# A change to a kernel

A Trainium2 kernel in raw Bass. Each change is traced through the code before it is run; then its result is given, and at the end why.

## The inputs

From the reference program:

~~~python
kernel_name = 'mk_adaln_d1_jaxref_r4_ac8eb7'
~~~

The reference program's inputs, by name, type and shape:

~~~text
L0_attn_input_tensor: float32 [8, 1024, 256]
L0_attn_Wx: float32 [512, 256]
L0_attn_Wz: float32 [512, 256]
L0_attn_conv_w: float32 [512, 1, 4]
L0_attn_conv_b: float32 [512]
L0_attn_Wb: float32 [512, 512]
L0_attn_Wc: float32 [512, 512]
L0_attn_Wdt: float32 [8, 512]
L0_attn_b_dt: float32 [8]
L0_attn_log_a: float32 [8]
L0_attn_d_param: float32 [8]
L0_attn_gn_w: float32 [512]
L0_attn_gn_b: float32 [512]
L0_attn_Wout: float32 [256, 512]
L0_ffn_attention_mask: float32 [4, 1, 1024, 1024]
L0_ffn_position_ids: int32 [4, 1024]
L0_ffn_router_w: float32 [256, 1]
L0_ffn_router_b: float32 [1]
L0_ffn_wq: float32 [256, 256]
L0_ffn_wk: float32 [256, 256]
L0_ffn_wv: float32 [256, 256]
L0_ffn_wo: float32 [256, 256]
L0_ffn_w1: float32 [256, 1024]
L0_ffn_w2: float32 [1024, 256]
L0_ffn_ln1: float32 [256]
L0_ffn_ln2: float32 [256]
L0_c: float32 [8, 256]
L0_wmod: float32 [256, 1536]
~~~

## The kernel

This version passes the check below. Parts that the changes do not touch are left out, as marked.

~~~python
from contextlib import ExitStack
import concourse.bass as bass
from concourse import mybir
from concourse.alu_op_type import AluOpType as ALU
F32 = mybir.dt.float32
BF16 = mybir.dt.bfloat16
I32 = mybir.dt.int32
U32 = mybir.dt.uint32
ACT = mybir.ActivationFunctionType
AX = mybir.AxisListType
P = 128
NB, L, D = 8, 1024, 256
MB = 4
INNER, HEADS, STATE, TAPS = 512, 8, 64, 4
T = L // P
KD, KC = D // P, INNER // P
HALF = L // 2
NG = 4
ROWS = 3 * NG
# ... lines 20 to 24 left out
MASKED = -1e30
ROPE_BASE = 10000.0
PI = 3.141592653589793
# ... lines 28 to 34 stand in the diff
def at(sem, b, k):
    return b * PER_BATCH[id(sem)] + k
def later(b):
    return not isinstance(b, int) or b > 0
# ... lines 39 to 48 left out
class Ring:
    def __init__(self, banks, filled, drained, short=0):
        self.banks, self.filled, self.drained, self.short = banks, filled, drained, short
    def bank(self, q):
        return self.banks[q % 4]
# ... lines 54 to 57 left out
    def read(self, b, q):
        return self.drained[q % 4], at(self.drained[q % 4], b, self.slot(b, q) // 4 + 1)
    def prev(self, b, q):
        return self.drained[q % 4], at(self.drained[q % 4], b, self.slot(b, q) // 4)
def adaln_block(nc, x, wxT, wzT, wbT, wcT, wdtT, woT, cols, bdt, loga, mask, pos, rw, rb,
                wqkv, wo, w1, w2, lncols, cT, wmod, out):
    ctx = ExitStack()
# ... lines 65 to 70 stand in the diff
        def chunk(c):
            return slice((c % 4) * P, (c % 4) * P + P)
        def sig(name, per=1):
            sem = ctx.enter_context(nc.semaphore(name))
            PER_BATCH[id(sem)] = per
            return sem
# ... lines 77 to 90 left out
        bdt_s = sb("bdt_s", [P, 1])
        arow = sb("arow", [P, HEADS])
        rw_s = sb("rw_s", [P, D])
        rb_s = sb("rb_s", [P, 1])
        ident = sb("ident", [P, P])
        identb = sb("identb", [P, P], BF16)
        causal = sb("causal", [P, 4, P], BF16)
# ... lines 98 to 102 left out
        ones4 = sb("ones4", [P, KC, T])
        spare = sb("spare", [P, 4])
# ... lines 105 to 110 stand in the diff
        invf = sb("invf", [P, 2, HD // 2])
        phase = sb("phase", [P, 2, 2, HD // 2])
# ... lines 113 to 118 left out
        xT = sb("xT", [P, KC, L])
        zs = sb("zs", [P, KC, L])
        BT = sb("BT", [P, 2, KC, HALF])
        CT = sb("CT", [P, 2, KC, HALF])
        EC = sb("EC", [P, KC * L])
        Lw = sb("Lw", [P, L], BF16)
# ... lines 125 to 130 left out
        Sst = sb("Sst", [P, KC, STATE])
        Sdc = sb("Sdc", [P, KC, STATE])
        Eg = sb("Eg", [P, 2 * HALF])
        Mt = sb("Mt", [P, 2, 2 * HALF])
        XB = sb("XB", [P, 2, 2, INNER])
# ... lines 136 to 165 left out
        R8 = xc[:, 0:2 * L].bitcast(BF16).rearrange("p (k n) -> p k n", k=NG)
        uq = xc[:, 2 * L:2 * L + 256]
        ut, ue, ul, dtt, da, lnd, dif, wx_ = (xc[:, 2304 + 64 * i:2368 + 64 * i] for i in range(8))
# ... lines 169 to 171 left out
        ECv = EC[:, :].rearrange("p (k n) -> p k n", k=KC)
        Rsrc = sb("Rsrc", [P, T, P], BF16)
# ... lines 174 to 184 left out
        for where, tiles in ((EC[:, 2048:4096].bitcast(BF16), range(0, 4)), (Mt[:, 1, :].bitcast(BF16), range(4, T))):
# ... lines 186 to 195 left out
        kT = EC[:, 3584:4096].rearrange("p (m n) -> p m n", m=4)
        wrow = Eg
# ... lines 198 to 203 stand in the diff
        xs, hs, hn, vza, vzb, x1s, hnT_, oT_ = (ftmp[:, i, :] for i in range(8))
        hnT = hnT_.rearrange("p (k n) -> p k n", k=KD)
        oT = oT_.rearrange("p (k n) -> p k n", k=KD)
        vz = ftmp[:, 3:5, :].rearrange("p a n -> p (a n)").rearrange("p (h n) -> p h n", h=FH)
        msel = Sst[:, 0:2, :].rearrange("p a n -> p (a n)")
        junk = oT_
        junkt = XB[:, 1, :, :].rearrange("p a b -> p (a b)")
        junkd = Mt[:, 0, 0:2 * D].rearrange("p (a n) -> p a n", a=2)
        mcin_s = sb("mcin_s", [P, KD, NB])
        mcin = mcin_s[:, :, :]
        wmod_s = xT[:, 0:3, :].rearrange("p k n -> p (k n)")[:, 0:KD * 6 * D].rearrange("p (k n) -> p k n", k=KD)
        mod8 = CT[0:NB, 1, :, :].rearrange("p a n -> p (a n)")[:, 0:6 * D]
        sgn8, abs8 = EC[0:NB, L:L + D], EC[0:NB, L + D:L + 2 * D]
        ps = [ctx.enter_context(nc.psum_tensor(f"ps{i}", [P, 512], F32)) for i in range(8)]
# ... lines 218 to 250 left out
        cd_filled = sig("cumdiff_filled", 2 * T)
        Eg_ready = sig("decay_ready", 2 * T)
        sc_filled = sig("scores_filled", 2 * T)
        Mt_ready = sig("masked_scores_ready", 2 * T)
# ... lines 255 to 260 stand in the diff
        y_ready = sig("y_ready", T)
        s_filled = sig("s_filled", T - 1)
        S_ready = sig("state_ready", T - 1)
        Sdc_ready = sig("state_decayed", T - 2)
# ... lines 265 to 313 left out
        proj = ring("proj", ps[0:4], 49, short=20)
        ffn = ring("ffn", ps[4:8], 26)
        J_Z, J_DT, J_UT, J_CUM, J_L, J_R, J_EC = 12, 28, 30, 32, 37, 38, 41
# ... lines 317 to 325 left out
        block = ctx.enter_context(nc.Block())
# ... lines 327 to 335 left out
        def _(sp):
            sp.dma_start(xin[:, 0:4, :], x[0, 0:HALF, :].rearrange("(t p) n -> p t n", p=P)).then_inc(xhead, 16)
# ... lines 338 to 340 left out
            sp.dma_start(xin[:, 4:T, :], x[0, HALF:L, :].rearrange("(t p) n -> p t n", p=P)).then_inc(x_loaded, 16)
            sp.dma_start(wx_s[:, :, :], kp(wxT)).then_inc(wxload, 16)
            sp.dma_start(wmod_s[:, :, 2 * D:], kp(wmod)[:, :, 2 * D:]).then_inc(mload2, 16)
            for dst, src in first_loads:
                sp.dma_start(dst, src).then_inc(wload, 16)
            for dst, src in mixer_loads:
                sp.dma_start(dst, src).then_inc(wload2, 16)
            for dst, src in ffn_loads:
                sp.dma_start(dst, src).then_inc(fload, 16)
# ... lines 350 to 367 left out
            def stores(b):
                for j in range(4):
                    rows = slice(2 * j, 2 * j + 2)
                    sp.wait_ge(x1_ready, at(x1_ready, b, j + 1))
                    sp.dma_start(x1_d[2 * j * P:2 * (j + 1) * P, :].rearrange("(t p) n -> p t n", p=P),
                                 xr[:, rows, :]).then_inc(x1_stored, 16)
                for j in range(4):
                    rows = slice(2 * j, 2 * j + 2)
                    sp.wait_ge(base_ready, at(base_ready, b, j + 1))
                    sp.dma_start(out[bass.ds(b * L + 2 * j * P, 2 * P), :].rearrange("(t p) n -> p t n", p=P),
                                 h2[:, rows, :]).then_inc(base_stored[j], 16)
# ... lines 379 to 392 left out
        def _(pool):
            g = nc.gpsimd
            n = [0]
            def link(ins):
                ins.then_inc(setup_pool, 1)
                n[0] += 1
                pool.wait_ge(setup_pool, n[0])
# ... lines 400 to 422 left out
            link(g.memset(halfmean[0:64, 0:64], 1.0 / STATE))
            link(g.memset(halfmean[64:128, 64:128], 1.0 / STATE))
# ... lines 425 to 433 left out
            link(g.memset(above[:, :], 0.0))
            link(g.memset(ones4[:, :, :], 1.0))
# ... lines 436 to 441 stand in the diff
            halves = spread[:, :].rearrange("p (s n) -> p s n", s=2)
            link(g.memset(spread[:, :], 1.0))
            link(g.affine_select(out=halves, in_=halves, compare_op=ALU.is_ge, fill=0.0, base=-ROWS,
                                 pattern=[[-64, 2], [0, 64]], channel_multiplier=1))
            link(g.affine_select(out=halves, in_=halves, compare_op=ALU.is_ge, fill=0.0, base=2 * ROWS - 1,
                                 pattern=[[64, 2], [0, 64]], channel_multiplier=-1))
            for src, value, first in ((Lsrc, 1.0, ROWS), (Rsrc, -1.0, 0)):
# ... lines 449 to 458 stand in the diff
            link(g.memset(phase[:, 0, 1, :], 0.25))
            link(g.memset(phase[:, 1, 1, :], PI / 2))
            link(g.memset(boff[:, :], 0.0))
            assert n[0] == SP_ALL, n[0]
            def carry(b, half):
                pool.wait_ge(*proj.read(b, J_EC + 4 * half + 3))
                pool.wait_ge(*proj.read(b, J_BC[half][7]))
                g.tensor_tensor(dec[:, :, 4 * half:4 * half + 4],
                                ECv[:, :, half * HALF + P - 1:(half + 1) * HALF:P],
                                ones4[:, :, 0:4], ALU.mult).then_inc(dec_ready, 1)
                pool.wait_ge(dec_ready, at(dec_ready, b, half + 1))
            def carry_columns(b, half, ks):
                for k in ks:
                    s = ECv[:, k, half * HALF:(half + 1) * HALF]
                    g.tensor_tensor(s, s, CT[:, half, k, :], ALU.mult).then_inc(CE_ready, 1)
            def scaled(b, c):
                pool.wait_ge(xt_filled, at(xt_filled, b, c + 1))
# ... lines 476 to 554 left out
        def _(act):
# ... lines 556 to 563 left out
            def ln_apply(b, half):
                act.wait_ge(rstd_ready, at(rstd_ready, b, 3 * half + 3))
                for t in range(4 * half, 4 * half + 4):
                    a.activation(xin[:, t, :], xin[:, t, :], ACT.Identity, bias=mrs[:, t:t + 1],
                                 scale=rstd[:, t:t + 1]).then_inc(xn_ready, 1)
            def ln_rows(b, half):
                act.wait_ge(mc_ready, at(mc_ready, b, 1))
                for k in range(KD):
                    q = J_H[half][k]
                    act.wait_ge(*proj.full(b, q))
                    a.activation(hT[:, k, half * HALF:(half + 1) * HALF], proj.bank(q)[:, :], ACT.Identity,
                                 bias=mc[:, k:k + 1], scale=mc[:, 2 + k:3 + k]).then_inc(proj.drained[q % 4], 1)
# ... lines 576 to 582 left out
            def second_norm(b):
                for j in range(4):
                    act.wait_ge(mrsb_ready, at(mrsb_ready, b, j + 1))
                    for t in (2 * j, 2 * j + 1):
                        a.activation(h2[:, t, :], xr[:, t, :], ACT.Identity, bias=mrsb[:, t:t + 1],
                                     scale=rstdb[:, t:t + 1]).then_inc(hn2_ready, 1)
            def x_copies(b, tiles):
                for half, ms in tiles:
                    for m in ms:
# ... lines 592 to 596 left out
                        ins.then_inc(proj.drained[q % 4], 1)
            def last_tap(b, half):
                if later(b):
                    act.wait_ge(out_filled, at(out_filled, b - 1, 2 * half + 2))
                for m in range(KC):
                    act.wait_ge(*proj.read(b, J_X[half][m]))
                    o = TAPS - 1 + half * HALF
                    a.activation(xT[:, m, half * HALF:(half + 1) * HALF], xcv[:, m, o:o + HALF], ACT.Identity,
                                 bias=cols_s[:, m, 4:5], scale=cols_s[:, m, 3:4]).then_inc(tap_ready, 1)
# ... lines 606 to 610 left out
            def z_silu(b, half, pair):
                for m in (2 * pair, 2 * pair + 1):
                    q = z_job(b, half, m)
                    act.wait_ge(*proj.full(b, q))
                    a.activation(zs[:, m, half * HALF:(half + 1) * HALF], proj.bank(q)[:, :], ACT.Silu
                                 ).then_inc(proj.drained[q % 4], 1)
            def softplus(b):
                a.preload_act_table_set("natural_log_exp_and_others")
                act.wait_ge(u_ready, at(u_ready, b, 1))
                a.activation(ue, ue, ACT.Exp, scale=-1.0).then_inc(l_ready, 1)
# ... lines 621 to 624 left out
                a.activation(lnd, lnd, ACT.Ln).then_inc(lnd_ready, 1)
            def bc_copies(b, half, ms):
# ... lines 627 to 642 stand in the diff
                    q = J_EC + half * KC + k
                    act.wait_ge(*proj.full(b, q))
                    a.activation(ECv[:, k, half * HALF:(half + 1) * HALF], proj.bank(q)[:, :], ACT.Exp
                                 ).then_inc(proj.drained[q % 4], 1)
            def scan(b, last):
                def decay(c):
                    for s in range(2):
# ... lines 650 to 656 stand in the diff
                        act.wait_ge(so_ready, at(so_ready, b - 1, 1))
                    act.wait_ge(xt_filled, at(xt_filled, b, c + 1))
                    if c >= 2:
# ... lines 660 to 671 stand in the diff
                    ln_apply(b + 1, 1)
            def ffn_wrow(b):
                for j in range(2):
                    act.wait_ge(*ffn.full(b, F_WROW + j))
                    bank = ffn.bank(F_WROW + j)
                    ins = a.activation(wrow[:, j * HALF:(j + 1) * HALF], bank[:, :], ACT.Copy)
                    ins.then_inc(ffn.drained[(F_WROW + j) % 4], 1)
            def ffn_hnT(b):
                act.wait_ge(*ffn.full(b, F_HNT))
                bank = ffn.bank(F_HNT)
                ins = a.activation(hnT_, bank[:, 0:D], ACT.Copy)
                ins.then_inc(ffn.drained[F_HNT % 4], 1)
            def ffn_v(b):
# ... lines 685 to 690 left out
                ins.then_inc(ffn.drained[F_V % 4], 1)
# ... lines 692 to 694 left out
            def ffn_qT(b):
                for j, dst in ((F_QT, qT), (F_KT, kT)):
# ... lines 697 to 699 left out
                    ins.then_inc(ffn.drained[j % 4], 1)
# ... lines 701 to 706 left out
            def ffn_AT(b):
                for j in range(4):
# ... lines 709 to 712 left out
                    ins.then_inc(ffn.drained[(F_AT + j) % 4], 1)
            def ffn_oT(b):
                act.wait_ge(*ffn.full(b, F_AV))
                a.activation(oT_, ffn.bank(F_AV)[:, 0:D], ACT.Copy).then_inc(ffn.drained[F_AV % 4], 1)
            def ffn_hnbT(b):
# ... lines 718 to 720 left out
                ins.then_inc(ffn.drained[F_HNBT % 4], 1)
            def ffn_gelu(b):
                for j in range(2):
# ... lines 724 to 727 left out
                    ins.then_inc(ffn.drained[(F_W1 + j) % 4], 1)
            def batch(b, f, last=False):
# ... lines 730 to 738 left out
                if f is None:
                    act.wait_ge(wload, 16 * len(first_loads))
                    act.wait_ge(aload, 16)
                    a.activation(arow[:, :], arow[:, :], ACT.Exp).then_inc(setup_act, 1)
# ... lines 743 to 758 left out
                if f is None:
                    act.wait_ge(mod_stored, 16)
                    act.wait_ge(setup_pool, SP_ALL)
# ... lines 762 to 822 left out
        def _(dve):
            v = nc.vector
            n = [0]
            def link(ins):
                ins.then_inc(setup_dve, 1)
                n[0] += 1
                dve.wait_ge(setup_dve, n[0])
# ... lines 830 to 865 left out
            dve.wait_ge(setup_pool, SP_ALL)
# ... lines 867 to 883 left out
            def conv(b, half, m2):
                pair = (2 * m2, 2 * m2 + 1)
                for tap in range(TAPS - 1):
                    for m in pair:
                        dst = xT[:, m, half * HALF:(half + 1) * HALF]
                        if tap == 0:
                            dve.wait_ge(tap_ready, at(tap_ready, b, half * KC + m + 1))
                        ins = v.scalar_tensor_tensor(dst, xcv[:, m, half * HALF + tap:half * HALF + tap + HALF],
                                                     cols_s[:, m, tap:tap + 1], dst, ALU.mult, ALU.add)
                        if tap == TAPS - 2:
                            ins.then_inc(conv_ready, 1)
                        elif m == pair[1]:
                            chV(dve, b, ins)
            def conv_first_half(b):
                if later(b):
                    dve.wait_ge(out_filled, at(out_filled, b - 1, 4))
                    dve.wait_ge(cd_filled, at(cd_filled, b - 1, 2 * T))
                dve.wait_ge(*proj.read(b, J_X[1][3]))
                chV(dve, b, v.memset(xcv[:, :, 0:TAPS - 1], 0.0))
                conv(b, 0, 0)
# ... lines 904 to 916 stand in the diff
                dve.wait_ge(l_ready, at(l_ready, b, 2))
                chD(dve, b, v.scalar_tensor_tensor(dtt, ut, 0.0, ul, ALU.max, ALU.add))
                v.tensor_tensor(da.rearrange("p (c h) -> p c h", c=T), dtt.rearrange("p (c h) -> p c h", c=T),
                                arow[:, :].unsqueeze(1).broadcast_to([P, T, HEADS]), ALU.mult).then_inc(da_ready, 1)
                v.tensor_scalar(lnd, dtt, DT_FLOOR, None, ALU.max).then_inc(da_ready, 1)
            def decay_parts(b):
                dve.wait_ge(*proj.full(b, J_CUM))
                v.tensor_copy(ctv, proj.bank(J_CUM)[:, 0:P].rearrange("p (a n) -> p a n", a=2)
                              ).then_inc(proj.drained[J_CUM % 4], 1)
# ... lines 926 to 939 left out
            def left_rows(b):
                dve.wait_ge(*proj.full(b, J_L))
                v.tensor_copy(Lw[:, :], proj.bank(J_L)[:, :].bitcast(BF16)).then_inc(proj.drained[J_L % 4], 1)
# ... lines 943 to 947 left out
            def scan(b, last):
                def weigh(c):
                    if c == T - 1:
                        return
                    if c == 0:
                        if later(b):
# ... lines 954 to 957 left out
                    v.tensor_tensor(XB[:, c % 2, 1, :].rearrange("p (h n) -> p h n", h=HEADS),
                                    ps[7][:, :].rearrange("p (h n) -> p h n", h=HEADS),
                                    dw[:, c, :].unsqueeze(2).broadcast_to([P, HEADS, STATE]),
                                    ALU.mult).then_inc(Bw_ready, 1)
                def masked(c):
# ... lines 963 to 970 stand in the diff
                        dve.wait_ge(Sdc_ready, at(Sdc_ready, b, c))
                    src = ps[5][:, 0:HALF // 2].rearrange("p (k n) -> p k n", k=KC)
                    if c:
                        ins = v.tensor_tensor(Sst[:, :, :], src, Sdc[:, :, :], ALU.add)
                    else:
                        ins = v.tensor_copy(Sst[:, :, :], src)
                    ins.then_inc(S_ready, 1)
                def skip(c):
# ... lines 979 to 982 left out
                    for e in range(2):
                        s = xT[:, e::2, c * P:(c + 1) * P]
# ... lines 985 to 987 left out
                def y_stats(part, first, end):
                    dve.wait_ge(y_ready, at(y_ready, b, end))
                    for k in range(KC):
                        ins = v.bn_stats(yst[:, k, 6 * part:6 * part + 6], xT[:, k, first * P:end * P])
                    chS(dve, b, ins)
# ... lines 993 to 996 left out
                for c in range(T):
# ... lines 998 to 1000 left out
                    if c == 3 and not last:
                        mod_column(b + 1)
                        ln_stats(b + 1, (0, 1))
                    if c == 4 and not last:
                        ln_stats(b + 1, (2, 3))
                        ln_var(b + 1, 0)
                    if c == 5 and not last:
# ... lines 1008 to 1020 stand in the diff
                take_waits()
                for k in range(KC):
# ... lines 1023 to 1028 left out
                chG(dve, b, v.tensor_copy(pk[:, 2:4, :], ps[4][:, 0:2 * KC].rearrange("p (a n) -> p a n", a=2)))
# ... lines 1030 to 1100 left out
            def ffn_onehot(b):
# ... lines 1102 to 1104 left out
                v.tensor_tensor(rank[:, :], rank[:, :], ffn.bank(F_RANK)[:, 0:T], ALU.add
                                ).then_inc(ffn.drained[F_RANK % 4], 1)
# ... lines 1107 to 1110 left out
            def ffn_pick(b):
# ... lines 1112 to 1115 left out
                ins.then_inc(ffn.drained[F_IDX % 4], 1)
# ... lines 1117 to 1167 left out
            def ffn_maskT(b):
                for j in range(2):
                    dve.wait_ge(*ffn.full(b, F_MT + j))
                    v.tensor_copy(mT[:, 4 * j:4 * j + 4, :].rearrange("p t n -> p (t n)"), ffn.bank(F_MT + j)[:, :]
                                  ).then_inc(ffn.drained[(F_MT + j) % 4], 1)
            def ffn_rope(b):
# ... lines 1174 to 1176 left out
                ins.then_inc(ffn.drained[F_QK % 4], 1)
# ... lines 1178 to 1192 left out
                v.tensor_copy(msel, ffn.bank(F_MSEL)[:, 0:P]).then_inc(ffn.drained[F_MSEL % 4], 1)
            def ffn_scores(b):
                dve.wait_ge(*ffn.read(b, F_MSEL))
                for r in range(4):
# ... lines 1197 to 1199 left out
                    v.scalar_tensor_tensor(scr[:, h, 0:NSEL],
                                           ffn.bank(q)[:, :].rearrange("p (m n) -> p m n", m=4)[:, :, 0:NSEL],
                                           float(HD) ** -0.5, msel[:, 0:NSEL].unsqueeze(1).broadcast_to([P, 4, NSEL]),
                                           ALU.mult, ALU.add).then_inc(ffn.drained[q % 4], 1)
# ... lines 1204 to 1214 left out
            def ffn_x1(b):
# ... lines 1216 to 1219 left out
                ins.then_inc(ffn.drained[q % 4], 1)
# ... lines 1221 to 1226 left out
            def ffn_end(b):
# ... lines 1228 to 1231 left out
                ins.then_inc(ffn.drained[q % 4], 1)
# ... lines 1233 to 1293 left out
        def _(pe):
            t_ = nc.tensor
# ... lines 1296 to 1316 left out
            def ln_in(b, half):
                if later(b):
                    if half == 0:
                        pe.wait_ge(Eg_ready, at(Eg_ready, b - 1, 2 * T))
                    else:
                        pe.wait_ge(Mt_ready, at(Mt_ready, b - 1, 2 * T))
# ... lines 1323 to 1348 left out
            def dt_proj(b):
                pe.wait_ge(xT_ready, at(xT_ready, b, 8))
                pe.wait_ge(*proj.prev(b, J_DT))
                for k in range(KC):
                    for i in range(4):
                        ins = t_.matmul(proj.bank(J_DT)[32 * i:32 * i + 32, 0:256], wdt_s[:, k, :],
                                        xT[:, k, 256 * i:256 * (i + 1)], start=k == 0, stop=k == KC - 1)
                ins.then_inc(proj.filled[J_DT % 4], 1)
# ... lines 1357 to 1370 stand in the diff
                for m in ms:
                    project(b, J_BC[half][m], wb_s if m < KC else wc_s, m % KC, xT, KC, half, first=m == 0)
            def decay_rows(b):
                pe.wait_ge(lr_ready, at(lr_ready, b, 1))
                for q, src in ((J_L, Lsrc), (J_R, Rsrc)):
                    pe.wait_ge(*proj.prev(b, q))
                    bank = proj.bank(q)[:, :].bitcast(BF16)
                    for c in range(T):
                        ins = t_.transpose(bank[:, c * P:(c + 1) * P], src[:, c, :], identb[:, :])
                    ins.then_inc(proj.filled[q % 4], 1)
            def carry_rows(b, half):
                pe.wait_ge(*proj.read(b, J_R))
                for k in range(KC):
                    q = J_EC + half * KC + k
                    pe.wait_ge(*proj.prev(b, q))
                    t_.matmul(proj.bank(q)[:, :], spread[:, :], R8[:, k, half * HALF:(half + 1) * HALF],
                              start=True, stop=True).then_inc(proj.filled[q % 4], 1)
            def inter(b, c):
                if c or later(b):
                    pe.wait_ge(y_ready, at(y_ready, b, c))
                if c:
                    pe.wait_ge(S_ready, at(S_ready, b, c))
                    pe.wait_ge(CE_ready, at(CE_ready, b, 4 * (c // 4) + 4))
                    for k in range(KC):
                        for r in range(2):
                            q = slice(64 * r, 64 * r + 64)
                            hh = (r + k) % 2
# ... lines 1398 to 1420 stand in the diff
                            pe.wait_ge(Bw_ready, at(Bw_ready, b, c))
                        for k in range(KC):
                            ins = t_.transpose(ps[7][:, k * P:(k + 1) * P], BT[:, c // 4, k, chunk(c)],
# ... lines 1424 to 1452 stand in the diff
                    pe.wait_ge(Bw_ready, at(Bw_ready, b, c + 1))
                    pe.wait_ge(Xd_ready, at(Xd_ready, b, c + 1))
                    if c or later(b):
                        pe.wait_ge(S_ready, at(S_ready, b, c))
                    for k in range(KC):
                        for r in range(2):
                            hh = (r + k) % 2
                            o, x = k * P + 64 * r, k * P + 64 * hh
                            ins = t_.matmul(ps[5][64 * r:64 * r + 64, k * STATE:(k + 1) * STATE],
                                            XB[:, c % 2, 1, o:o + STATE], XB[:, c % 2, 0, x:x + STATE],
                                            start=True, stop=True)
                    ins.then_inc(s_filled, 1)
                for i in range(4):
# ... lines 1466 to 1475 stand in the diff
                turn(0)
# ... lines 1477 to 1487 stand in the diff
                t_.matmul(ps[4][:, 0:2 * KC], halfmean[:, :], pk[:, 0:2, :].rearrange("p a n -> p (a n)"),
                          start=True, stop=True).then_inc(pk_filled, 1)
            def out_(b):
                pe.wait_ge(wog_ready, at(wog_ready, b, 1))
                for j in range(4):
                    pe.wait_ge(gd_ready, at(gd_ready, b, 4 * (j // 2) + 4))
                    for i in range(2):
                        t = 2 * j + i
                        for k in range(KC):
                            ins = t_.matmul(ps[4 + j][:, i * D:(i + 1) * D], xT[:, k, t * P:(t + 1) * P],
# ... lines 1498 to 1613 left out
            def ffn_w1(b):
                pe.wait_ge(*ffn.read(b, F_HNBT))
                for j in range(2):
# ... lines 1617 to 1619 left out
                    for i in range(4):
                        f = 4 * j + i
                        for k in range(KD):
                            ins = t_.matmul(bank[:, i * P:(i + 1) * P], w1_s[:, k, f * P:(f + 1) * P], hnT[:, k, :],
                                            start=k == 0, stop=k == KD - 1)
                    ins.then_inc(ffn.filled[(F_W1 + j) % 4], 1)
            def ffn_w2(b):
# ... lines 1627 to 1630 left out
                for f in range(FT):
                    ins = t_.matmul(bank[:, 0:D], gT[:, f, :], w2_s[:, f, :], start=f == 0, stop=f == FT - 1)
                ins.then_inc(ffn.filled[F_W2 % 4], 1)
            def batch(b, f):
                if f is None:
# ... lines 1636 to 1643 stand in the diff
                if f is not None:
                    gn_stats(f)
# ... lines 1646 to 1660 left out
                if f is None:
                    pe.wait_ge(wload2, 16 * len(mixer_loads))
                    pe.wait_ge(setup_dve, SD_MIX)
                    pe.wait_ge(setup_pool, SP_ALL)
# ... lines 1665 to 1711 left out
            keep_busy(8, ps[3])
            mod_columns()
            keep_busy(6, ps[3])
            ln_in(0, 0)
            keep_busy(3, ps[3])
            batch(0, None)
            pe.wait_ge(fload, 16 * len(ffn_loads))
            pe.wait_ge(setup_dve, SD_ALL)
# ... lines 1720 to 1727 stand in the diff
            gn_stats(f)
            z_proj(f, 0, (3,))
# ... lines 1730 to 1766 left out
    columns = np.concatenate([
        arr("L0_attn_conv_w")[:, 0, :], arr("L0_attn_conv_b")[:, None],
        np.repeat(arr("L0_attn_d_param"), rep)[:, None], arr("L0_attn_gn_w")[:, None],
        arr("L0_attn_gn_b")[:, None]], axis=1)
# ... lines 1771 to 1795 left out
~~~

## The check

Each version is built for the chip and then run in the instruction-level simulator with its race detector on. The run must end, and the outputs must be finite and agree with the reference within bounds. A version can fail by a data race, a semaphore race, a deadlock, NaN or inf, wrong values, a read of memory that it has not written, or a refusal by the build. The simulator fills memory that was never written with NaN and refuses most reads of bytes that still belong to an earlier tile.

## Change 1, to the kernel above

~~~diff
--- before.py
+++ after.py
@@ -28,7 +28,7 @@
 ROUND = 12582912.0
 TWO_PI = (6.28125, 0.0019352436065673828, 6.35732715934e-08)
 SD_MOD, SD_MIX, SD_ALL = 11, 13, 17
-SP_ALL = 48
+SP_ALL = 47
 DT_FLOOR = 2.0 ** -60
 CHAINS = {"A": 4, "V": 9, "D": 7, "S": 3, "G": 20, "R": 45}
 PER_BATCH = {}
@@ -65,6 +65,13 @@
     with ctx:
         def sb(name, shape, dt=F32):
             return ctx.enter_context(nc.sbuf_tensor(name, shape, dt))
+        PAIR, LONG = 192, 128
+        def halves(ap):
+            return ap.rearrange("p k (a n) -> p k a n", a=2)
+        def by_pair(t):
+            return t[:, 0:2 * PAIR].rearrange("p (a n) -> p a n", a=2)
+        def half(e):
+            return slice(64 * e, 64 * e + 64)
         def y_tile(k, rows=slice(0, P)):
             o = (k % 2) * 2 * P + (k // 2) * P
             return ps[4 + k % 2][rows, o:o + P]
@@ -105,6 +112,8 @@
         negone = sb("negone", [P, T])
         mhalf = sb("mhalf", [P, T])
         upto = sb("upto", [P, P])
+        upto_x = sb("upto_x", [P, P])
+        uqx = sb("uqx", [P, 2 * P])
         headsel = sb("headsel", [P, NG])
         spread = sb("spread", [P, P], BF16)
         Lsrc = sb("Lsrc", [P, T, P], BF16)
@@ -198,6 +207,7 @@
         Pm = Mt[:, 0, :].rearrange("p (t n) -> p t n", t=T)
         Pmb = Mt[:, 0, :].bitcast(BF16).rearrange("p (t n a) -> p t n a", t=T, a=2)[:, :, :, 1]
         mrows = Mt[:, 1, :]
+        xsw = Mt[:, :, :].rearrange("p a (r n) -> p a r n", r=2)[:, :, :, 2 * PAIR:HALF]
         mT = XB[:, 0, :, :].rearrange("p a b -> p (a b)").rearrange("p (t n) -> p t n", t=T)
         gT = XB[:, 1, :, :].rearrange("p a b -> p (a b)").rearrange("p (t n) -> p t n", t=FT)
         ftmp = sb("ftmp", [P, 8, D])
@@ -255,6 +265,7 @@
         xt_filled = sig("xt_filled", T)
         bt_filled = sig("bt_filled", T - 1)
         Xd_ready = sig("Xd_ready", T)
+        swapped_ready = sig("swapped_tokens_ready", T)
         scaled_ready = sig("scaled_tokens_ready", T)
         Bw_ready = sig("Bw_ready", T - 1)
         y_filled = sig("y_filled", T)
@@ -436,6 +447,9 @@
             link(g.memset(upto[:, :], 1.0))
             link(g.affine_select(out=upto[:, :], in_=upto[:, :], compare_op=ALU.is_ge, fill=0.0,
                                  base=0, pattern=[[1, P]], channel_multiplier=-1))
+            link(g.tensor_copy(upto_x[:, :], upto[:, :]))
+            link(g.memset(upto_x[64:128, 0:64], 1.0))
+            link(g.memset(upto_x[0:64, 64:128], 0.0))
             link(g.memset(hsum, 0.0))
             link(g.affine_select(out=hsum, in_=hsum, compare_op=ALU.not_equal, fill=1.0, base=0,
                                  pattern=[[-1, NG], [-NG, 32]], channel_multiplier=1))
@@ -449,10 +463,6 @@
                 link(g.memset(src[:, :, :], 0.0))
                 for half in range(2):
                     link(g.memset(src[:, :, 64 * half + first:64 * half + first + ROWS], value))
-            for half in range(2):
-                block = slice(64 * half + 2 * ROWS, 64 * half + 2 * ROWS + NG)
-                link(g.memset(Lsrc[64:128, :, block], 1.0))
-                link(g.memset(Rsrc[0:64, :, block], MASKED))
             for i in range(HD // 2):
                 link(g.memset(invf[:, :, i:i + 1], 1.0 / ROPE_BASE ** (2.0 * i / HD)))
             link(g.memset(phase[:, :, 0, :], 0.0))
@@ -627,16 +637,29 @@
                 for m in ms:
                     q = J_BC[half][m]
                     act.wait_ge(*proj.full(b, q))
-                    a.activation((BT if m < KC else CT)[:, half, m % KC, :], proj.bank(q)[:, :], ACT.Copy
-                                 ).then_inc(proj.drained[q % 4], 1)
+                    if m < KC and m % 2:
+                        src = halves(proj.bank(q)[:, :].rearrange("p (c n) -> p c n", c=4))
+                        dst = halves(BT[:, half, m, :].rearrange("p (c n) -> p c n", c=4))
+                        for e in range(2):
+                            ins = a.activation(dst[:, :, e, :], src[:, :, 1 - e, :], ACT.Copy)
+                    else:
+                        ins = a.activation((BT if m < KC else CT)[:, half, m % KC, :], proj.bank(q)[:, :], ACT.Copy)
+                    ins.then_inc(proj.drained[q % 4], 1)
             def w_exp(b):
                 act.wait_ge(dif_ready, at(dif_ready, b, 1))
                 a.activation(wx_, dif, ACT.Exp).then_inc(wexp_ready, 1)
             def right_rows(b):
                 act.wait_ge(*proj.full(b, J_R))
                 bank = proj.bank(J_R)[:, :].bitcast(BF16)
+                src = halves(bank.rearrange("p (c n) -> p c n", c=T))
                 for k in range(NG):
-                    ins = a.activation(R8[:, k, :], bank, ACT.Copy, scale=headsel[:, k:k + 1])
+                    dst = halves(R8[:, k, :].rearrange("p (c n) -> p c n", c=T))
+                    if k % 2:
+                        for e in range(2):
+                            ins = a.activation(dst[:, :, e, :], src[:, :, 1 - e, :], ACT.Copy,
+                                               scale=headsel[:, k:k + 1])
+                    else:
+                        ins = a.activation(R8[:, k, :], bank, ACT.Copy, scale=headsel[:, k:k + 1])
                 ins.then_inc(proj.drained[J_R % 4], 1)
             def ec(b, half):
                 for k in range(KC):
@@ -650,7 +673,7 @@
                         act.wait_ge(cd_filled, at(cd_filled, b, 2 * c + s + 1))
                         if c or later(b):
                             act.wait_ge(Mt_ready, at(Mt_ready, b, 2 * (c - 1) + s + 1 if c else 0))
-                        a.activation(Eg[:, s * HALF:(s + 1) * HALF], ps[s][:, :], ACT.Exp
+                        a.activation(Eg[:, s * HALF:s * HALF + 2 * PAIR], ps[s][:, 0:2 * PAIR], ACT.Exp
                                      ).then_inc(Eg_ready, 1)
                 def tokens(c):
                     if c == 0 and later(b):
@@ -660,12 +683,26 @@
                         act.wait_ge(y_filled, at(y_filled, b, c - 1))
                         act.wait_ge(s_filled, at(s_filled, b, c - 1))
                     a.activation(XB[:, c % 2, 0, :], ps[6][:, :], ACT.Copy).then_inc(Xd_ready, 1)
+                def swap(c):
+                    if c >= 2:
+                        act.wait_ge(xt_filled, at(xt_filled, b, c - 1))
+                    elif later(b):
+                        act.wait_ge(xt_filled, at(xt_filled, b - 1, T))
+                    src = halves(xT[:, 1::2, c * P:(c + 1) * P])
+                    dst = halves(xsw[:, c % 2, :, :])
+                    for e in range(2):
+                        ins = a.activation(dst[:, :, e, :], src[:, :, 1 - e, :], ACT.Copy)
+                    ins.then_inc(swapped_ready, 1)
+                swap(0)
+                swap(1)
                 decay(0)
                 tokens(0)
                 for c in range(1, T):
                     if c == T - 1 and not last:
                         ln_apply(b + 1, 0)
                     tokens(c)
+                    if c < T - 1:
+                        swap(c + 1)
                     decay(c)
                 if not last:
                     ln_rows(b + 1, 0)
@@ -904,13 +941,22 @@
                 conv(b, 0, 1)
             def dt_rows(b):
                 dve.wait_ge(*proj.full(b, J_DT))
-                v.tensor_scalar(uq, proj.bank(J_DT)[:, 0:256], bdt_s[:, :], None, ALU.add
-                                ).then_inc(proj.drained[J_DT % 4], 1)
+                src = halves(proj.bank(J_DT)[:, 0:256].rearrange("p (i n) -> p i n", i=2))
+                dst = halves(uqx[:, :].rearrange("p (i n) -> p i n", i=2))
+                v.tensor_scalar(uq, proj.bank(J_DT)[:, 0:256], bdt_s[:, :], None, ALU.add)
+                for e in range(2):
+                    ins = v.tensor_scalar(dst[:, :, e, :], src[:, :, 1 - e, :], bdt_s[:, :], None, ALU.add)
+                ins.then_inc(proj.drained[J_DT % 4], 1)
             def dt_cols(b):
                 dve.wait_ge(*proj.full(b, J_UT))
-                src = proj.bank(J_UT)[:, 0:256].rearrange("p (t q r) -> p q t r", t=2, q=4)[:, :, :, 0:HEADS]
-                v.tensor_copy(ut.rearrange("p (q t h) -> p q t h", q=4, t=2), src
-                              ).then_inc(proj.drained[J_UT % 4], 1)
+                for e in range(2):
+                    for t in range(2):
+                        o = e * 2 * P + t * P
+                        src = proj.bank(J_UT)[:, o:o + P].rearrange("p (q r) -> p q r", q=4)[:, :, 0:HEADS]
+                        dst = ut.rearrange("p (q t h) -> p q t h", q=4, t=2)[:, :, t, :]
+                        ins = v.tensor_copy(dst.rearrange("p q (a e s) -> p q a e s", a=2, e=2)[:, :, :, e, :],
+                                            src.rearrange("p q (a e s) -> p q a e s", a=2, e=2)[:, :, :, e, :])
+                ins.then_inc(proj.drained[J_UT % 4], 1)
                 dve.wait_ge(*proj.read(b, J_UT))
                 v.scalar_tensor_tensor(ue, ut, -1.0, ut, ALU.mult, ALU.max).then_inc(u_ready, 1)
             def decay_steps(b):
@@ -963,8 +1009,9 @@
                     for s in range(2):
                         dve.wait_ge(sc_filled, at(sc_filled, b, 2 * c + s + 1))
                         dve.wait_ge(Eg_ready, at(Eg_ready, b, 2 * c + s + 1))
-                        v.tensor_tensor(Mt[:, c % 2, s * HALF:(s + 1) * HALF], ps[2 + s][:, :],
-                                        Eg[:, s * HALF:(s + 1) * HALF], ALU.mult).then_inc(Mt_ready, 1)
+                        o = s * HALF
+                        v.tensor_tensor(Mt[:, c % 2, o:o + 2 * PAIR], ps[2 + s][:, 0:2 * PAIR],
+                                        Eg[:, o:o + 2 * PAIR], ALU.mult).then_inc(Mt_ready, 1)
                 def state(c):
                     dve.wait_ge(s_filled, at(s_filled, b, c + 1))
                     if c:
@@ -1008,13 +1055,13 @@
                         ln_stats(b + 1, (4, 5, 6, 7))
                         ln_var(b + 1, 1)
                         chA.end()
-                    if c == 6:
-                        y_stats(0, 0, 4)
                     if c < T - 1:
                         state(c)
                     else:
                         y_stats(1, 4, 7)
                     skip(c)
+                    if c == 6:
+                        y_stats(0, 0, 4)
                 y_stats(2, 7, 8)
                 chS.end()
             def out_(b):
@@ -1357,14 +1404,19 @@
             def dt_cols(b):
                 pe.wait_ge(*proj.prev(b, J_UT))
                 pe.wait_ge(*proj.read(b, J_DT))
-                for i in range(2):
-                    ins = t_.transpose(proj.bank(J_UT)[:, i * P:(i + 1) * P], uq[:, i * P:(i + 1) * P], ident[:, :])
+                for e in range(2):
+                    for i in range(2):
+                        o = e * 2 * P + i * P
+                        ins = t_.transpose(proj.bank(J_UT)[:, o:o + P], (uqx if e else uq)[:, i * P:(i + 1) * P],
+                                           ident[:, :])
                 ins.then_inc(proj.filled[J_UT % 4], 1)
             def decay_sums(b):
                 pe.wait_ge(*proj.prev(b, J_CUM))
                 pe.wait_ge(da_ready, at(da_ready, b, 1))
                 bank = proj.bank(J_CUM)
-                t_.matmul(bank[:, 0:64], upto[:, :], da, start=True, stop=True)
+                for e, sums in enumerate((upto, upto_x)):
+                    t_.matmul(bank[:, 0:64].rearrange("p (c e s) -> p c e s", e=2, s=2)[:, :, e, :], sums[:, :],
+                              da.rearrange("p (c e s) -> p c e s", e=2, s=2)[:, :, e, :], start=True, stop=True)
                 t_.matmul(bank[:, 64:128], ones4[:, 0, 0:1].broadcast_to([P, P]), da, start=True, stop=True
                           ).then_inc(proj.filled[J_CUM % 4], 1)
             def bc_proj(b, half, ms):
@@ -1398,23 +1450,44 @@
                             t_.matmul(y_tile(k, slice(64 * hh, 64 * hh + 64)), Sst[q, k, :],
                                       ECv[q, k, c * P:(c + 1) * P], start=k < 2, stop=True,
                                       skip_group_check=k >= 2)
-            def intra(b, c):
+            def intra_long(b, c):
                 pe.wait_ge(Xd_ready, at(Xd_ready, b, c + 1))
                 pe.wait_ge(Mt_ready, at(Mt_ready, b, 2 * c + 2))
                 for h in range(HEADS):
                     k, hh = h // 2, h % 2
-                    r = (hh + k) % 2
-                    ins = t_.matmul(y_tile(k, slice(64 * hh, 64 * hh + 64)),
-                                    XB[:, c % 2, 0, h * STATE:(h + 1) * STATE],
-                                    Mt[:, c % 2, r * HALF + k * P:r * HALF + (k + 1) * P],
-                                    start=c == 0, stop=True, skip_group_check=c > 0)
+                    rows, o = half(k % 2), (hh + k) % 2 * HALF + k // 2 * PAIR
+                    t_.matmul(y_tile(k, half(hh)), XB[rows, c % 2, 0, h * STATE:(h + 1) * STATE],
+                              Mt[rows, c % 2, o:o + LONG], start=c == 0 and k < 2, stop=True,
+                              skip_group_check=c > 0 or k >= 2)
+            def intra_short(b, c):
+                for h in range(HEADS):
+                    k, hh = h // 2, h % 2
+                    rows, o = half(1 - k % 2), (hh + k) % 2 * HALF + k // 2 * PAIR
+                    ins = t_.matmul(y_tile(k, half(hh))[:, 64:128], XB[rows, c % 2, 0, h * STATE:(h + 1) * STATE],
+                                    Mt[rows, c % 2, o + LONG:o + PAIR], start=False, stop=True,
+                                    skip_group_check=True)
                 ins.then_inc(y_filled, 1)
+            def settle():
+                for r in range(2):
+                    for d in range(2):
+                        t_.matmul(ps[6 + r][half(d), 0:256].rearrange("p (a n) -> p a n", a=4),
+                                  identb[half(r), half(r)], causal[half(r), :, half(r)], start=True, stop=True)
+            def last_output(b):
+                inter(b, T - 1)
+                pe.wait_ge(Xd_ready, at(Xd_ready, b, T))
+                pe.wait_ge(Bw_ready, at(Bw_ready, b, T - 1))
+                settle()
+                intra_long(b, T - 1)
+                settle()
+                intra_short(b, T - 1)
             def scan(b, last):
                 def turn(c):
                     if c or later(b):
                         pe.wait_ge(Xd_ready, at(Xd_ready, b, c))
+                    pe.wait_ge(swapped_ready, at(swapped_ready, b, c + 1))
                     for k in range(KC):
-                        ins = t_.transpose(ps[6][:, k * P:(k + 1) * P], xT[:, k, c * P:(c + 1) * P], ident[:, :])
+                        ins = t_.transpose(ps[6][:, k * P:(k + 1) * P], xsw[:, c % 2, k // 2, :] if k % 2 else xT[:, k, c * P:(c + 1) * P],
+                                           ident[:, :])
                     ins.then_inc(xt_filled, 1)
                     if c < T - 1:
                         if c or later(b):
@@ -1424,29 +1497,40 @@
                                                ident[:, :])
                         ins.then_inc(bt_filled, 1)
                 def cumdiff(c):
-                    for s in range(2):
+                    for r in range(2):
                         if c or later(b):
-                            pe.wait_ge(Eg_ready, at(Eg_ready, b, 2 * (c - 1) + s + 1 if c else 0))
-                        r = slice(64 * s, 64 * s + 64)
-                        for d in (slice(0, 64), slice(64, 128)):
-                            t_.matmul(ps[s][d, :], Lw[r, c * P + d.start:c * P + d.stop],
-                                      R8[r, :, c * P:(c + 1) * P], start=True, stop=False)
-                    for s in range(2):
-                        r = slice(64 * s, 64 * s + 64)
-                        for d in (slice(0, 64), slice(64, 128)):
-                            ins = t_.matmul(ps[s][d, :].rearrange("p (a n) -> p a n", a=NG)[:, :, d],
-                                            identb[r, r], causal[r, :, r], start=False, stop=True)
-                        ins.then_inc(cd_filled, 1)
-                def scores(c):
+                            pe.wait_ge(Eg_ready, at(Eg_ready, b, 2 * (c - 1) + r + 1 if c else 0))
+                        q = half(r)
+                        for e in range(2):
+                            t_.matmul(by_pair(ps[r])[half(e), :, 0:LONG], Lw[q, c * P + 64 * e:c * P + 64 * e + 64],
+                                      R8[q, e::2, c * P:(c + 1) * P], start=True, stop=True)
+                    for r in range(2):
+                        q = half(r)
+                        for e in range(2):
+                            t_.matmul(by_pair(ps[r])[half(1 - e), :, LONG:PAIR],
+                                      Lw[q, c * P + 64 * (1 - e):c * P + 64 * (1 - e) + 64],
+                                      R8[q, e::2, c * P + 64:(c + 1) * P], start=False, stop=True,
+                                      skip_group_check=True)
+                def diagonal(c, r):
+                    for d in range(2):
+                        out = ps[r][half(d), 0:2 * PAIR].rearrange("p (a t n) -> p a t n", a=2, t=3)[:, :, 0::2, :]
+                        ins = t_.matmul(out, identb[half(r), half(r)],
+                                        causal[half(r), :, half(r)].rearrange("p (a t) n -> p a t n", a=2),
+                                        start=False, stop=True, skip_group_check=True)
+                    ins.then_inc(cd_filled, 1)
+                def scores(c, pair):
                     if c or later(b):
                         pe.wait_ge(Mt_ready, at(Mt_ready, b, 2 * c))
-                    for k in range(KC):
-                        for s in range(2):
-                            r, o = slice(64 * s, 64 * s + 64), chunk(c).start
-                            for d in (slice(0, 64), slice(64, 128)):
-                                ins = t_.matmul(ps[2 + s][d, k * P:(k + 1) * P],
-                                                BT[r, c // 4, k, o + d.start:o + d.stop],
-                                                CT[r, c // 4, k, chunk(c)], start=True, stop=True)
+                    o, w = chunk(c).start, pair * PAIR
+                    for k in (2 * pair, 2 * pair + 1):
+                        for r in range(2):
+                            t_.matmul(ps[2 + r][half(k % 2), w:w + LONG], BT[half(r), c // 4, k, o + 64 * (k % 2):o + 64 * (k % 2) + 64],
+                                      CT[half(r), c // 4, k, chunk(c)], start=True, stop=True)
+                    for k in (2 * pair, 2 * pair + 1):
+                        for r in range(2):
+                            ins = t_.matmul(ps[2 + r][half(1 - k % 2), w + LONG:w + PAIR],
+                                            BT[half(r), c // 4, k, o + 64 * (1 - k % 2):o + 64 * (1 - k % 2) + 64],
+                                            CT[half(r), c // 4, k, o + 64:o + P], start=True, stop=True)
                             if k == KC - 1:
                                 ins.then_inc(sc_filled, 1)
                 def state(c):
@@ -1466,10 +1550,13 @@
                     left = 2 if b == NB - 1 else 0
                     pe.wait_ge(proj.drained[i], at(proj.drained[i], b + 1, 0) - left)
                 pe.wait_ge(*proj.read(b, J_BC[1][7]))
-                scores(0)
+                scores(0, 0)
+                scores(0, 1)
                 pe.wait_ge(*proj.read(b, J_L))
                 pe.wait_ge(*proj.read(b, J_R))
                 cumdiff(0)
+                diagonal(0, 0)
+                diagonal(0, 1)
                 if later(b):
                     for i in range(4):
                         pe.wait_ge(ffn.drained[i], at(ffn.drained[i], b - 1 + 1, 0))
@@ -1477,11 +1564,19 @@
                 for c in range(T - 1):
                     turn(c + 1)
                     cumdiff(c + 1)
-                    scores(c + 1)
+                    diagonal(c + 1, 0)
+                    norm = c == T - 2 and not last
+                    if norm:
+                        diagonal(c + 1, 1)
+                    scores(c + 1, 0)
                     inter(b, c)
-                    if c == T - 2 and not last:
+                    scores(c + 1, 1)
+                    intra_long(b, c)
+                    if norm:
                         ln_in(b + 1, 0)
-                    intra(b, c)
+                    else:
+                        diagonal(c + 1, 1)
+                    intra_short(b, c)
                     state(c)
             def gn_stats(b):
                 pe.wait_ge(pk_ready, at(pk_ready, b, 1))
@@ -1636,8 +1731,7 @@
                     pe.wait_ge(wxload, 16)
                 x_proj(b, 0, (0,))
                 if f is not None:
-                    inter(f, T - 1)
-                    intra(f, T - 1)
+                    last_output(f)
                 x_proj(b, 0, (1,))
                 ln_in(b, 1)
                 x_proj(b, 0, (2,))
@@ -1720,8 +1814,7 @@
             for b in range(1, NB):
                 batch(b, b - 1)
             f = NB - 1
-            inter(f, T - 1)
-            intra(f, T - 1)
+            last_output(f)
             pe.wait_ge(Eg_ready, at(Eg_ready, f, 2 * T))
             pe.wait_ge(Mt_ready, at(Mt_ready, f, 2 * T))
             z_proj(f, 0, range(3))
~~~

### Trace

1. Hunks in order.
- `SP_ALL` 48 to 47.
- New helpers `PAIR`=192, `LONG`=128, `halves`, `by_pair`, `half` in the body of `adaln_block`.
- New SBUF tensors `upto_x` [P,128] and `uqx` [P,256], fp32.
- `xsw`: columns 384:512 of each 512 block of `Mt`.
- New semaphore `swapped_ready`, T per batch.
- Pool: three links for `upto_x` added, four links for `Lsrc`/`Rsrc` removed.
- ScalarE: `bc_copies` and `right_rows` swap 64-column halves for odd m below `KC` and for odd k; `decay` narrows to 384 columns; new `swap` writes `xsw` from `xT`.
- VectorE: `dt_rows` three ops from the J_DT bank; `dt_cols` four copies; `masked` narrowed; `y_stats(0, 0, 4)` moved behind `skip(6)`.
- PE: `dt_cols` four transposes; `decay_sums` strided; `intra` split into `intra_long`/`intra_short`; `settle` on ps[6], ps[7]; `turn` reads `xsw`; `cumdiff`, `diagonal`, `scores` repacked in ps[0..3]; new scan order; `last_output`.

2. Link count. Added 3, removed 2×2=4; 48+3−4=47, which meets `assert n[0] == SP_ALL`. The SBUF growth is 512+1024 bytes per partition; the total cannot be formed from the printed lines.

3. Name scoping. The pool function assigns its own local `halves` and loops over a local `half`; it calls neither helper. In ScalarE, `bc_copies(b, half, ms)` takes `half` as an integer and calls only `halves`, which resolves to the outer function. In PE, `half` is a parameter of functions such as `ln_in`, `bc_proj` and `carry_rows`; `intra_long`, `settle`, `cumdiff`, `scores` take the outer one. The Lsrc/Rsrc loop with `for half in range(2)` lies inside the pool function. Lines 186 to 195 at the outer level are left out; the printed head binds `where, tiles`.

4. `upto_x`. `tensor_copy` then two memsets, each through `link`, which waits on `setup_pool`, so the Q7 cores are ordered. PE waits `setup_pool` for `SP_ALL` in its first `batch`. Whether that precedes `decay_sums` is in left-out lines; `upto` comes from the same chain.

5. `xsw` against the other users of `Mt`. `masked` now writes `o:o+384` for o=0, 512; `xsw` holds 384:512 and 896:1024. `intra_long` reads o..o+128 and `intra_short` o+128..o+192 with o in {0,192,512,704}; the highest end is 896. The ranges are disjoint, and all read columns are written.

6. Slot reuse in `swap`. `swap(2)` waits `xt_filled` ≥ 1, the end of `turn(0)`, which read slot 0. `swap(7)` waits for 6, the end of `turn(5)`, slot 1. `turn(c)` waits `swapped_ready` c+1; swaps 0..7 give 8 = T increments. On ScalarE the order is tokens(c), swap(c+1), decay(c); `turn(c+1)` needs `Xd_ready` c+1 (tokens(c)) and swap(c+1), both ahead of decay(c), whose `cumdiff(c)` PE issued before `turn(c+1)`. For c=0: swap(0), swap(1), decay(0), tokens(0); PE runs cumdiff(0), both diagonals, turn(0). For c≥1, decay(c) second half needs `diagonal(c, 1)`, issued at the latest after `intra_long(c-1)`, which needs `Mt_ready` 2c from `masked(c-1)`, behind decay(c−1). The chain points backward; no cycle.

7. Can `skip(c)` overwrite `xT` chunk c under `swap(c)`? `skip(c)` follows `y_filled`, which follows `Xd_ready` c+1, `xt_filled` c+1 and `swapped_ready` c+1. The wait lines of `skip` are left out, but it consumes the y tile. That increment sits on the second activation of the swap, on a FIFO queue. The read of `xT` by swap(0) follows ScalarE's own Silu and many later waited steps.

8. Do the aliases of `Mt` from the FFN phase meet swap(0) and swap(1)? `Pm`, `Pmb` are all of `Mt[:, 0, :]`, `mrows` all of `Mt[:, 1, :]`, and the list at line 185 uses `Mt[:, 1, :]` as bf16. In the old code the first scan write to `Mt` was `masked(0)`, behind `sc_filled` from PE and `Eg_ready` from ScalarE. Now ScalarE writes into both slots at the top of `scan(b)` with only `act.wait_ge(xt_filled, at(xt_filled, b - 1, T))`, long met. FFN of batch b−1 overlaps batch b's front; PE waits for all `ffn.drained` only after `scores(0)`, so the FFN PE work precedes scan in PE order. ScalarE's own `ffn_gelu` waits on late FFN banks, which follow the PE reads of `Pm`. The users of the line-185 views are left out.

9. Those line-185 views in the tail of a scan. `ln_apply(b + 1, 0)` comes at c=7 after swap(7), and `ln_apply(b + 1, 1)` follows decay(7), which follows `turn(7)` on PE; at line 185 tiles 0..3 map to EC and tiles 4..7 to `Mt[:, 1, :]`, while `ln_apply` writes `xin`. If a DMA fills those views, its wait is left out. `intra` of chunk 7 read `Mt[:,1]` late in the old code too, so any writer had to follow it, and `turn(7)` precedes it on PE.

10. Row tiles in one bank. The Trainium skill, page PSUM — Partial Sum Buffer, states that two TensorE writes from different row tiles of one tiling mode into one bank × quadrant collide. In `intra_long`, k sets both bank 4+k%2 and row half k%2, so each bank sees one row tile; `intra_short` uses the opposite half into the same banks. In `inter`, hh=(r+k)%2, so each bank half sees one row tile r; `intra_long` then hits both partition halves with rows k%2, differing from `inter` for one half. The new order places spacers between: `scores(c+1, 1)` between `inter` and `intra_long`, `diagonal(c+1, 1)` or `ln_in` between long and short, `settle` in `last_output`. No semaphore separates them. The spacers are matmuls, partly in both row tiles; `diagonal(c+1, 1)` is only two matmuls on row half 1. Between long and short: the last long matmuls are k=3 (rows 1, bank 5); diagonal uses rows 1; the first short matmuls are k=0 (rows 1, bank 4), whose last row-0 write was k=2, h=5, followed by two k=3 and two diagonal matmuls. Short k=1 (rows 0, bank 5) follows four row-1 matmuls after k=3. The Trainium skill, page TensorE, states that matmuls start and end in order but overlap across row groups; order of completion alone does not exclude overlap. This is a possible bank conflict that no printed wait closes; how many spacers suffice, the Trainium skill does not say.

11. Written bits. `cumdiff`: e=0 `start=True` on partitions 0:64, e=1 on 64:128, columns 0:128 and 192:320. The second group, `start=False`, finds columns 128:192 and 320:384 clear and overwrites; `diagonal` adds on 0:64, 128:192 and the pair twins, all set. All 384 columns are written in both halves. `intra_long` at c=0: k=0,1 clear their bank half, k=2,3 overwrite on clear bits, `intra_short` adds on set bits. `decay_sums`: three single matmuls, data kept.

12. `settle`. ps[6] is free after `Xd_ready` T, ps[7] after `Bw_ready` T−1, both waited. ps[6+r] takes only row half r. Later FFN writers are on PE, behind `y` consumers for banks 4, 5; banks 6, 7 last saw small row tiles many matmuls earlier.

13. Mask arithmetic. Even k: sources 0:64 see targets 0:128 with the causal block on 0:64; sources 64:128 see targets 64:128 in the short slot. Odd k swaps tokens in `BT`, `R8`, `xsw` and dt, so partitions 64:128 hold sources 0:64. One doubt: `R8` is swapped back to natural target order for odd k, and `upto_x` has block [64:128, 0:64]=1, [0:64, 64:128]=0, the correct prefix in swapped order. `weigh` pairs swapped `BT` with swapped `dw`, and `state(c)` pairs the product with the tokens from `xsw`. The head split (a e s) selects pairs of heads by k parity, matching h//2.

14. Weighing. Counts, semaphores, coverage and indices close. No fault is certain. The riskiest accesses are `intra_short` on ps[4], ps[5] from the opposite row tile, separated only by `diagonal(c + 1, 1)`, `ln_in` or `settle()`, and swap(0)'s early write into `Mt`, resting on ScalarE's earlier FFN waits. The forecast leans to a pass, with a bank conflict next.

Verdict before the run: it passes the check (chance of passing: 57 in 100).

### Result

The version failed with a data race.

~~~text
PsumBankConflict: PSUM bank conflict (core 0): PE WRITE(ps4) and the earlier PE WRITE(ps4) both use PSUM bank 4, partitions 0-31, and nothing orders them: the earlier instruction is PE instruction #263 and engine PE is only synchronized with PE instructions through #224. PSUM collision: two Tensor Engine matmuls from different row tiles (stationary operands at SBUF partitions 0 and 64, tiling mode 64x64) write the same PSUM bank quadrant (partitions 0-63 and 0-63) without ordering. The PE array runs different row tiles of one tiling mode concurrently; on trn2 this is NRT error 1004 (PSUM_COLLISION) at 4 or more fp32 columns per matmul and silently wrong sums at 1-2 columns.
Prior Instruction I-8888 :  PE Matmult out=[dt.float32@ps4_set+128:[[512, 64], [1, 128]]] in=[dt.float32@Mt_set+192:[[2048, 64], [1, 128]], dt.float32@XB_set+256:[[2048, 64], [1, 64]]] start_tensor_calc=False stop_tensor_calc=True tile_size=(64, 64) tile_position=(0, 0) 
Current Instruction I-8894 :  PE Matmult out=[dt.float32@ps4_set+64:[[512, 64], [1, 64]]] in=[dt.float32@Mt_set+131200:[[2048, 64], [1, 64]], dt.float32@XB_set+131072:[[2048, 64], [1, 64]]] start_tensor_calc=False stop_tensor_calc=True tile_size=(64, 64) tile_position=(64, 0) 
~~~

## Trying a fix

Step 10 found it: on ps4, `intra_long` k=2 (#263, rows 0, columns 128:256) precedes `intra_short` k=0 (rows 64, columns 64:128), ordered only through #224. Completion waits must separate long from short, and likewise `inter` from `intra_long`; spacer matmuls cannot.

~~~diff
--- before.py
+++ after.py
@@ -270,4 +270,5 @@
         Bw_ready = sig("Bw_ready", T - 1)
         y_filled = sig("y_filled", T)
+        rows_done = sig("row_tiles_done", 2 * T - 1)
         y_ready = sig("y_ready", T)
         s_filled = sig("s_filled", T - 1)
@@ -1448,8 +1449,11 @@
                             q = slice(64 * r, 64 * r + 64)
                             hh = (r + k) % 2
-                            t_.matmul(y_tile(k, slice(64 * hh, 64 * hh + 64)), Sst[q, k, :],
-                                      ECv[q, k, c * P:(c + 1) * P], start=k < 2, stop=True,
-                                      skip_group_check=k >= 2)
+                            ins = t_.matmul(y_tile(k, slice(64 * hh, 64 * hh + 64)), Sst[q, k, :],
+                                            ECv[q, k, c * P:(c + 1) * P], start=k < 2, stop=True,
+                                            skip_group_check=k >= 2)
+                    ins.then_inc(rows_done, 1)
             def intra_long(b, c):
+                if c:
+                    pe.wait_ge(rows_done, at(rows_done, b, 2 * c))
                 pe.wait_ge(Xd_ready, at(Xd_ready, b, c + 1))
                 pe.wait_ge(Mt_ready, at(Mt_ready, b, 2 * c + 2))
@@ -1457,8 +1461,10 @@
                     k, hh = h // 2, h % 2
                     rows, o = half(k % 2), (hh + k) % 2 * HALF + k // 2 * PAIR
-                    t_.matmul(y_tile(k, half(hh)), XB[rows, c % 2, 0, h * STATE:(h + 1) * STATE],
-                              Mt[rows, c % 2, o:o + LONG], start=c == 0 and k < 2, stop=True,
-                              skip_group_check=c > 0 or k >= 2)
+                    ins = t_.matmul(y_tile(k, half(hh)), XB[rows, c % 2, 0, h * STATE:(h + 1) * STATE],
+                                    Mt[rows, c % 2, o:o + LONG], start=c == 0 and k < 2, stop=True,
+                                    skip_group_check=c > 0 or k >= 2)
+                ins.then_inc(rows_done, 1)
             def intra_short(b, c):
+                pe.wait_ge(rows_done, at(rows_done, b, 2 * c + 1))
                 for h in range(HEADS):
                     k, hh = h // 2, h % 2
~~~

Per batch, long 0 brings `rows_done` to 1, then each `inter` c to 2c and each long c to 2c+1, ending at 15 = 2T−1. Each wait counts only earlier PE work, so no deadlock arises, and later increments follow the wait. One more semaphore is needed. The failure came in the first chunk, so a later race on the early `swap` write into `Mt`, or a wrong value, may still be hidden. A pass is somewhat likelier than not. Chance of passing: 66 in 100.

The patched version passed the check.

The run confirms that the patched version passes the check; it was not run on a chip. The patch cures the fault and gives up any overlap between `inter`, long and short matmuls, even where quadrants differ. The wait between `inter` and `intra_long` was not tested alone. `settle` stays, though the waits now order its neighbours.

## Why change 1 failed

The Trainium skill, page PSUM — Partial Sum Buffer, gives the rule: different row tiles may not write one bank at the same time, and software must synchronize them. The check applies it per quadrant and credits no spacer matmuls. Before the change `intra` read all 128 partitions of `XB`, so this pair did not exist. On trn2 an overlap gives error 1004; whether these two writes overlap across the matmuls between them was not run.

The trace in hindsight. Step 10 found the pair and wrote "No semaphore separates them", then left open how many spacers suffice. Step 14 turned that into "No fault is certain" and a pass. The unchecked assumption was that unwaited matmuls count as ordering. The printed `intra_short` has no wait, and `half(k % 2)` against `half(1 - k % 2)` into the same `y_tile` quadrants recurs on every chunk, whatever the schedule.

Step 10 counted by bank, not by quadrant: "last row-0 write was k=2, h=5, followed by two k=3 and two diagonal matmuls". That holds for bank 4 as a whole, but h=5 writes partitions 64:128. The first short matmul writes 0:64, last written from rows 0:64 by h=4, with five matmuls between where `diagonal(c + 1, 1)` is the spacer.

The second pair named there, `inter` against `intra_long`, is closed in the patched version by `rows_done`; its failure alone is not run. The early `swap(0)` write into `Mt` remains in that version and drew no report.

To carry over. When a change splits matmuls into row tiles, list for each PSUM bank quadrant the successive writers with their row tile. Wherever the row tile changes within one tiling mode, look for a wait that can pass only once the earlier matmul has completed, directly or through another engine, or for an explicit drain, and count unwaited matmuls in between as no ordering.
